# A change to a kernel

A Trainium2 kernel in raw Bass. Each change is traced through the code before it is run; then its result is given, and at the end why.

## The inputs

From the reference program:

~~~python
kernel_name = 'mk_vit_tower_d1_tok_img1024_r4_3bfeac'
~~~

The reference program's inputs, by name, type and shape:

~~~text
x: float32 [16, 4, 128, 256]
L0_tok_w1: float32 [32, 128]
L0_tok_b1: float32 [32]
L0_tok_w2: float32 [512, 32]
L0_tok_b2: float32 [512]
L0_attn_W_qkv: float32 [768, 256]
L0_attn_b_qkv: float32 [768]
L0_attn_W_o: float32 [256, 256]
L0_attn_b_o: float32 [256]
L0_ffn_gate_w: float32 [64, 256]
L0_ffn_gate_bias: float32 [64]
L0_ffn_eg_w: float32 [64, 128, 256]
L0_ffn_eu_w: float32 [64, 128, 256]
L0_ffn_ed_w: float32 [64, 256, 128]
L0_ffn_sg_w: float32 [256, 256]
L0_ffn_su_w: float32 [256, 256]
L0_ffn_sd_w: float32 [256, 256]
~~~

## The kernel

This version passes the check below. Parts that the changes do not touch are left out, as marked.

~~~python
import concourse.bass as bass
from concourse import mybir
from contextlib import ExitStack
F32 = mybir.dt.float32
BF16 = mybir.dt.bfloat16
I32 = mybir.dt.int32
ALU = mybir.AluOpType
ACT = mybir.ActivationFunctionType
AX = mybir.AxisListType.X
SP, PE = mybir.EngineType.SP, mybir.EngineType.PE
P = 128
NB = 16
NG = 4
D = 256
KT = D // P
TOKENS = NB * P
HID = 32
HEADS, HD = 16, 16
GH = 4
NGRP = HEADS // GH
E, INTER, TOPK = 64, 128, 6
# ... lines 22 to 26 left out
SLOTS = E * REGION
ROW = D + 2 * TOPK + 1
W_AT, S_AT, ID_AT = D, D + TOPK, D + 2 * TOPK
NTILES = (TOKENS * TOPK - E) // P + E
U = 8
NT = -(-NTILES // U) * U
RING = 8
NACC = 4
WCOLS = KT * 2 * INTER + D
_at = 0
C_AT = {}
# ... lines 38 to 42 left out
def wait(eng, sem, n):
    if not isinstance(n, int) or n > 0:
        eng.wait_ge(sem, n)
def build(nc, x, w1t, b1, w2t, b2, wqkv, bqk, bv, wo, bo, gate, gbias, sgu, sd, wexp, const, out):
    ds = bass.ds
    slots_dram = nc.dram_tensor("slot_rows", (SLOTS + P, ROW), F32, kind="Internal").ap()
    acc_dram = [nc.dram_tensor(f"acc{a}", (TOKENS + P, D), F32, kind="Internal").ap() for a in range(NACC)]
    with ExitStack() as ctx:
# ... lines 51 to 57 left out
        def c(name, rows=P):
            at, n = C_AT[name]
            return const_sb[0:rows, at:at + n]
# ... lines 61 to 63 left out
        before_b = sb("before_b", [P, P], BF16)
        ones_b = sb("ones_b", [P, P], BF16)
# ... lines 66 to 71 left out
        wqkv_sb = sb("wqkv_sb", [P, KT, 3 * D])
        bqk_sb = sb("bqk_sb", [P, 4])
# ... lines 74 to 76 left out
        gate_sb = sb("gate_sb", [P, KT, E])
# ... lines 78 to 81 left out
        x_sb = sb("x_sb", [P, NB, NG, D])
# ... lines 83 to 88 left out
        h_all = sb("h_all", [P, NB, D])
        st = sb("st", [P, 2, 6])
        mv = sb("mv", [P, 2, 2])
        rs = sb("rs", [P, 4, 2])
        xn = sb("xn", [P, 2, D])
        xnt = sb("xnt", [P, 2, KT, P])
        qt = sb("qt", [P, 2, 2, P])
        kt = sb("kt", [P, 2, 2, P])
        kmask = sb("kmask", [P, 2, HEADS, P])
# ... lines 98 to 102 left out
        ot_sb = sb("ot_sb", [P, NGRP, P])
        rden = sb("rden", [P, HEADS])
        o_sb = sb("o_sb", [P, D])
        ont = sb("ont", [P, KT, P])
        row = sb("row", [P, 2, ROW])
        x2t = sb("x2t", [P, KT, P])
        gth = sb("gth", [P, E])
# ... lines 110 to 119 left out
        sel_b = sb("sel_b", [P, 2, E], BF16)
        selsum = sb("selsum", [P, E], BF16)
# ... lines 122 to 126 left out
        slot_ix = sb("slot_ix", [P, 2, TOPK], I32)
# ... lines 128 to 152 left out
        psS, psT, psO, psA, psX, psC = ps[0:2], ps[2:4], ps[4], ps[5], ps[6], ps[7]
        psG, psU, psD = ps[0:2], ps[2:4], ps[4:6]
        s = {}
        def S(name):
            if name not in s:
                s[name] = sem(name)
            return s[name]
        weights_in = [S(f"weights_in{i}") for i in range(15)]
        const_in = S("const_in")
# ... lines 162 to 172 stand in the diff
                     "t_chain", "t_count", "t_cum", "t_past", "t_rows", "t_rowf", "t_bcast", "tab_ready",
                     "pad_ready", "myslot_ready",
                     "xt_done", "xt_ready", "up_done", "silu_done", "h_ready", "h_turned", "ht_ready",
                     "down_done", "wt_done", "y_ready", "fin_chain", "fin_ready"):
            S(name)
        scattered = [S(f"scattered{i}") for i in range(2)]
# ... lines 179 to 185 left out
        CH = 4 * D
        NCH = TOKENS * D // P // CH
        fin_sb = flat.rearrange("p (i a n) -> p i a n", a=NACC, n=CH)
        block = ctx.enter_context(nc.Block())
# ... lines 190 to 199 stand in the diff
        def tile_loop(eng, step, first, last):
            for t in range(first, U):
                step(0, t, t)
            with eng.Fori(1, NT // U - 1) as i:
                for q in range(U):
                    step(i, q, U * i + q)
            for t in range(NT - U, last + 1):
                step(NT // U - 1, t - (NT - U), t)
        def loaded(src, engine, most):
            why = "the table's making bounds it for any counts"
            _, vals = nc.values_load_multi_w_load_instructions(src, engines=[engine], min_val=0, max_val=max(most),
# ... lines 211 to 214 left out
        def _(sp):
# ... lines 216 to 223 left out
            sp.dma_start(wqkv_sb[:], wqkv).then_inc(weights_in[4], 16)
            sp.dma_start(bqk_sb[:], bqk).then_inc(weights_in[5], 16)
            sp.dma_start(bv_sb[:], bv.to_broadcast([P, D])).then_inc(weights_in[6], 16)
            sp.dma_start(wo_sb[:], wo).then_inc(weights_in[7], 16)
            sp.dma_start(bo_sb[:], bo.to_broadcast([P, D])).then_inc(weights_in[8], 16)
            sp.dma_start(gbias_sb[:], gbias.to_broadcast([P, E])).then_inc(weights_in[9], 16)
            sp.dma_start(gate_sb[:], gate).then_inc(weights_in[10], 16)
# ... lines 231 to 239 left out
            sp.dma_start(slots_dram[SLOTS:SLOTS + P, :], c("pad")).then_inc(acc_zero, 16)
            sp.wait_ge(S("pad_ready"), 1)
            with sp.Fori(0, E // 4) as e:
                for at in loaded(pad_ix[0:1, ds(4 * e, 4)], SP, (SLOTS - P,) * 4):
                    sp.dma_start(slots_dram[ds(at, P), :], c("pad")).then_inc(padded, 16)
            sp.wait_ge(padded, 16 * E)
            sp.wait_ge(acc_zero, 16 * (NACC * 5 + 1))
            for par in range(2):
                sp.wait_ge(scattered[par], 16 * TOPK * NB // 2)
            sp.wait_ge(S("tab_ready"), 4)
            def load_tile(i, q, t):
                wait(sp, S("down_done"), t - RING + 1)
                at, slot, ex, fresh = loaded(tab_i[0:1, ds(t, 1), :].rearrange("p a b -> p (a b)"), SP,
# ... lines 253 to 255 left out
                wait(sp, added[q % NACC], 16 * ((U * i + q - q % NACC) // NACC - 1) if isinstance(i, int)
                     else 16 * (2 * i + q // NACC - 1))
                sp.dma_start(xring[:, q, :], slots_dram[ds(at, P), :]).then_inc(xt_in[q], 16)
# ... lines 259 to 274 left out
                sp.wait_ge(fin_out[k], 16 * NCH // 2)
        @block.gpsimd
        def _(pool):
            nc.gpsimd.memset(zeros, 0.0).then_inc(S("zeros_ready"), 1)
# ... lines 279 to 306 stand in the diff
                pool.wait_ge(S("y_ready"), t + 1)
                wait(pool, added[a], 16 * turn)
                pool.sem_inc(S("pool_step"), 1)
                nc.gpsimd.indirect_dma_start(
                    out=acc_dram[a],
                    out_offset=bass.IndirectOffsetOnAxis(ap=xring[:, q, ID_AT:ID_AT + 1].bitcast(I32), axis=0),
                    in_=y[:, a, :], in_offset=None, compute_op=ALU.add).then_inc(added[a], 16)
            tile_loop(pool, add_tile, 0, NT - 1)
        @block.scalar
        def _(act):
            for j in range(4):
                act.wait_ge(x_in[j], 16)
                for b in range(4 * j, 4 * j + 4, 2):
                    if b:
                        act.wait_ge(S("sum_act"), b // 2)
                    nc.scalar.activation(junk, x_sb[:, b, :, :].rearrange("p g d -> p (g d)"), ACT.Identity,
                                         accum_out=xsum[:, b:b + 1]).then_inc(S("sum_act"), 1)
            act.wait_ge(S("tok_hid"), 1)
            nc.scalar.activation(gel[:, 3, :], gel[:, 2, :], ACT.Tanh, scale=0.7978845608028654).then_inc(
                S("tok_tanh"), 1)
            act.wait_ge(S("tok_shift"), 1)
# ... lines 328 to 337 stand in the diff
                        last = nc.scalar.activation(prob[:, sp, j, :], psS[sp][:, j * P:(j + 1) * P], ACT.Exp,
                                                    bias=nmax[:, sp, j:j + 1], scale=HD ** -0.5)
                    last.then_inc(S("exp_done"), 1)
                def turn(g):
                    n, sp = NGRP * b + g, g % 2
                    act.wait_ge(S("prob_transposed"), n + 1)
# ... lines 344 to 392 stand in the diff
                    wait(act, S("sh_chain"), 2 * (j - 1) + m + 1)
                    nc.scalar.activation(sth[:, m, :], psG[m][:], ACT.Tanh, scale=0.5).then_inc(S("gu_tanh"), 1)
            def tile_step(i, q, t):
                u = t + 1
                if has(u, 0, NT - 1):
                    act.wait_ge(S("xt_done"), u + 1)
                    wait(act, S("up_done"), u - 1)
                    nc.scalar.copy(xt[:, (q + 1) % 2].rearrange("p a k -> p (a k)"),
                                   psT[(q + 1) % 2][:, 0:D]).then_inc(S("xt_ready"), 1)
                if has(t, 0, NT - 1):
                    act.wait_ge(S("up_done"), t + 1)
                    wait(act, S("h_ready"), t - 1)
                    nc.scalar.activation(silu[:, q % 2, :], psS[q % 2][:, 0:INTER], ACT.Silu).then_inc(
                        S("silu_done"), 1)
                if has(t - 1, 0, NT - 1):
                    act.wait_ge(S("h_turned"), t)
                    wait(act, S("down_done"), t - 2)
                    nc.scalar.copy(ht[:, (q + 1) % 2, :], ps[4 + (q + 1) % 2][:, 0:P]).then_inc(S("ht_ready"), 1)
            tile_loop(act, tile_step, -1, NT)
        @block.vector
        def _(dve):
            tok = [0]
            def link(ins, chain, base, count):
                count[0] += 1
                ins.then_inc(S(chain), 1)
                dve.wait_ge(S(chain), base + count[0])
            def start(chain):
                dve.sem_clear(S(chain))
# ... lines 421 to 425 left out
            nc.vector.tensor_copy(before_b[:], c("before"))
# ... lines 427 to 438 left out
            for j in range(4):
                dve.wait_ge(x_in[j], 16)
                for b in range(4 * j + 1, 4 * j + 4, 2):
                    nc.vector.reduce_sum(xsum[:, b:b + 1], x_sb[:, b, :, :].rearrange("p g d -> p (g d)"),
                                         axis=AX).then_inc(S("sum_dve"), 1)
# ... lines 444 to 450 left out
            nc.vector.tensor_tensor(gel[:, 2, :], gel[:, 0, :], gel[:, 1, :], ALU.mult).then_inc(S("tok_hid"), 1)
            dve.wait_ge(S("tok_tanh"), 1)
            nc.vector.scalar_tensor_tensor(out=gel[:, 4, :], in0=gel[:, 3, :], scalar=1.0, in1=gel[:, 0, :],
                                           op0=ALU.add, op1=ALU.mult).then_inc(S("tok_hid"), 1)
# ... lines 455 to 464 left out
            link(nc.vector.tensor_reduce(wsm[:, 1, :], wexpd[:], axis=AX, op=ALU.add), "tok_chain", 0, tok)
            link(nc.vector.reciprocal(wsm[:, 2, :], wsm[:, 1, :]), "tok_chain", 0, tok)
            link(nc.vector.tensor_tensor(wtok[:], wexpd[:], wsm[:, 2, :].unsqueeze(2).to_broadcast([P, NB, NG]),
                                         ALU.mult), "tok_chain", 0, tok)
            def image(t, img):
                return t[:, ds(img, 1), :].rearrange("p a d -> p (a d)")
            def mix(a, g):
                hb = image(h_all, a)
                xg = x_sb[:, ds(a, 1), g, :].rearrange("p a d -> p (a d)")
                wg = wtok[:, ds(a, 1), g:g + 1].rearrange("p a d -> p (a d)")
                if g == 0:
                    dve.sem_clear(S("mix_chain"))
                    nc.vector.tensor_scalar(hb, xg, wg, None, ALU.mult).then_inc(S("mix_chain"), 1)
                    return
# ... lines 479 to 487 stand in the diff
                dve.wait_ge(S("ln_chain"), base + k)
                def done(ins):
                    ins.then_inc(S("ln_chain"), 1)
                if k == 0:
                    done(nc.vector.tensor_scalar(v, mv[:, lo:hi, 1], EPS, None, ALU.add))
                elif k == 1:
                    done(nc.vector.tensor_single_scalar(z.bitcast(I32), v.bitcast(I32), 1, ALU.arith_shift_right))
                elif k == 2:
                    done(nc.vector.tensor_scalar(y.bitcast(I32), z.bitcast(I32), -1.0, float(0x5F3759DF), ALU.mult,
                                                 ALU.add))
                elif k in (3, 8):
                    done(nc.vector.tensor_tensor(r, y, y, ALU.mult))
                elif k in (4, 9):
                    done(nc.vector.tensor_tensor(r, r, v, ALU.mult))
                elif k == 5:
                    done(nc.vector.tensor_scalar(z, r, 0.375, -1.25, ALU.mult, ALU.add))
                elif k == 6:
                    done(nc.vector.tensor_tensor(z, z, r, ALU.mult))
                elif k == 7:
                    done(nc.vector.scalar_tensor_tensor(out=y, in0=z, scalar=1.875, in1=y, op0=ALU.add,
                                                        op1=ALU.mult))
                elif k == 10:
                    done(nc.vector.tensor_scalar(z, r, -0.5, 1.5, ALU.mult, ALU.add))
                elif k == ROOT:
                    done(nc.vector.tensor_tensor(y, y, z, ALU.mult))
            def apply(src, dst, which):
                return nc.vector.tensor_scalar(dst, src, mv[:, which, 0:1], rs[:, 1, which:which + 1],
                                               ALU.subtract, ALU.mult)
            def smax_of(b, g):
                n, sp = NGRP * b + g, g % 2
                dve.wait_ge(S("scores_done"), n + 1)
                nc.vector.tensor_reduce(smax[:, sp, :], psS[sp][:].rearrange("p (a k) -> p a k", a=GH), axis=AX,
                                        op=ALU.max).then_inc(S("max_done"), 1)
            def nmax_of(b, g):
                n, sp = NGRP * b + g, g % 2
                dve.wait_ge(S("max_done"), n + 1)
                wait(dve, S("exp_done"), n - 1)
                nc.vector.tensor_scalar(nmax[:, sp, :], smax[:, sp, :], -HD ** -0.5, None, ALU.mult).then_inc(
                    S("nmax_ready"), 1)
            def v_evac(a, q):
                dve.wait_ge(S("v_done"), a + 1)
                wait(dve, S("pv_done"), NGRP * (a - 1))
                nc.vector.tensor_tensor(vaug[:, q, :, 0:HD], psA[:, 0:D].rearrange("p (h d) -> p h d", d=HD),
                                        bv_sb[:].rearrange("p (h d) -> p h d", d=HD), ALU.add).then_inc(
                    S("v_ready"), 1)
# ... lines 533 to 543 left out
            ROUTE = 12
            def route(d, q, k):
# ... lines 546 to 558 left out
                if k == 1:
                    done(nc.vector.tensor_reduce(gmx[:, 0:EG], score[:].rearrange("p (g e) -> p g e", g=EG),
                                                 axis=AX, op=ALU.max))
# ... lines 562 to 575 left out
                elif k == 8:
                    nc.vector.tensor_scalar(sel_b[:, q, :], topr[:, 0:E], -BIG, None, ALU.is_equal).then_inc(
# ... lines 578 to 588 left out
            def place(d, q, k):
                if k == 0:
                    dve.sem_clear(S("d_chain"))
                    dve.wait_ge(S("pos_done"), d + 1)
                    nc.vector.tensor_tensor(key0[:], psC[:, 0:E], c("ebase"), ALU.add).then_inc(S("key_read"), 1)
                    nc.vector.tensor_tensor(selsum[:], selsum[:], sel_b[:, q, :], ALU.add).then_inc(
                        S("d_chain"), 1)
                elif k == 1:
                    dve.wait_ge(S("key_read"), d + 1)
                    nc.vector.tensor_tensor(key[:], key0[:], sel_b[:, q, :], ALU.mult).then_inc(S("d_chain"), 1)
                elif k == 2:
                    dve.wait_ge(S("d_chain"), 2)
                    nc.vector.max(key8[:], key[:]).then_inc(S("d_chain"), 1)
                elif k == 3:
                    dve.wait_ge(S("d_chain"), 3)
                    nc.vector.tensor_scalar(slot_ix[:, q, :], key8[:, 0:TOPK], 1.0, None, ALU.subtract)
                    nc.vector.tensor_scalar(row[:, q, S_AT:S_AT + TOPK], key8[:, 0:TOPK], 1.0, None, ALU.subtract)
                    for n in range(TOPK):
                        nc.vector.scalar_tensor_tensor(
                            out=wjunk[:, n, :], in0=key[:], scalar=key8[:, n:n + 1], in1=masked[:, q, 0:E],
                            op0=ALU.is_equal, op1=ALU.mult, accum_out=wraw[:, n:n + 1]).then_inc(S("d_chain"), 1)
                elif k == 4:
                    dve.wait_ge(S("d_chain"), 3 + TOPK)
# ... lines 612 to 704 stand in the diff
            dve.wait_ge(S("t_count"), 1)
            lt(nc.vector.tensor_scalar(cnt_i[:, 0:1], psX[0:E, 0:1], float(P - 1), None, ALU.add))
            lt(nc.vector.tensor_single_scalar(cnt_i[:, 1:2], cnt_i[:, 0:1], 7, ALU.arith_shift_right))
            lt(nc.vector.tensor_copy(nt_f[:, 1:2], cnt_i[:, 1:2]))
            nc.vector.tensor_scalar(nt_f[:, 2:3], nt_f[:, 1:2], 0.0, None, ALU.is_gt)
            lt(nc.vector.scalar_tensor_tensor(out=tab[:, 0, 0:E], in0=psX[0:1, E:2 * E], scalar=-1.0,
                                              in1=c("ebase", 1), op0=ALU.add, op1=ALU.add))
# ... lines 712 to 714 left out
            lt(nc.vector.tensor_copy(cum[:], psX[0:E, 0:1]))
# ... lines 716 to 734 left out
            nc.vector.tensor_scalar(myslot[:], psC[:, 0:NT], c("part"), None, ALU.add).then_inc(
                S("myslot_ready"), 1)
            dve.wait_ge(S("myslot_ready"), 1)
            for j in range(4):
                for m in range(2):
                    dve.wait_ge(S("gu_tanh"), 2 * j + m + 1)
                    nc.vector.scalar_tensor_tensor(out=sth[:, m, :], in0=sth[:, m, :], scalar=1.0, in1=psG[m][:],
                                                   op0=ALU.add, op1=ALU.mult).then_inc(S("sh_mul"), 1)
# ... lines 743 to 751 left out
                for n in range(4):
                    hb = h_all[:, 4 * j + n, :]
                    dve.wait_ge(S("shared_done"), 4 * j + n + 1)
                    nc.vector.tensor_tensor(hb, hb, psD[n % 2][:, 0:D], ALU.add).then_inc(S("h2_ready"), 1)
            def tile_step(i, q, t):
# ... lines 757 to 768 left out
                if has(v, 0, NT - 1):
                    dve.wait_ge(S("down_done"), t - 1)
                    dve.wait_ge(S("wt_done"), t - 1)
                    turn = (2 * i + (q - 2) // NACC)
                    wait(dve, added[a], 16 * turn)
                    nc.vector.tensor_scalar(y[:, a, :], ps[6 + q % 2][:, 0:D], wtile[:, a, :], None,
                                            ALU.mult).then_inc(S("y_ready"), 1)
            tile_loop(dve, tile_step, 0, NT + 1)
            for j in range(NCH):
# ... lines 778 to 782 left out
                nc.vector.tensor_tensor(f[0], f[0], f[1], ALU.add).then_inc(S("fin_chain"), 1)
                nc.vector.tensor_tensor(f[2], f[2], f[3], ALU.add).then_inc(S("fin_chain"), 1)
                dve.wait_ge(S("fin_chain"), base + 1)
                nc.vector.tensor_tensor(f[0], f[0], rest, ALU.add).then_inc(S("fin_chain"), 1)
                dve.wait_ge(S("fin_chain"), base + 3)
                nc.vector.tensor_tensor(f[0], f[0], f[2], ALU.add).then_inc(S("fin_ready"), 1)
        @block.tensor
        def _(pe):
            def mm(*a, **k):
                return nc.tensor.matmul(*a, **k)
            def both(dst, lhs, rhs):
                for k in range(KT):
                    last = mm(dst, lhs(k), rhs(k), start=k == 0, stop=k == KT - 1)
                return last
            pe.wait_ge(weights_in[0], 16)
            pe.wait_ge(S("sum_act"), NB // 2)
            pe.wait_ge(S("sum_dve"), NB // 2)
            mm(psA[0:HID, 0:NB], w1_sb[:], xsum[:], start=True, stop=True).then_inc(S("tok_h"), 1)
            pe.wait_ge(weights_in[2], 16)
            pe.wait_ge(S("tok_hid"), 2)
            for g in range(NG):
                last = mm(psA[:, g * NB:(g + 1) * NB], w2_sb[:, g, :], gel[:, 4, :], start=True, stop=True)
            last.then_inc(S("tok_w"), 1)
            for k in (4, 7, 10, 11, 12):
# ... lines 807 to 820 stand in the diff
                    pe.wait_ge(S("exp_done"), n + 1)
                    wait(pe, S("probt_ready"), n - 1)
                    for j in range(GH):
                        last = nc.tensor.transpose(psT[sp][:, j * P:(j + 1) * P], prob[:, sp, j, :], ident)
                    last.then_inc(S("prob_transposed"), 1)
# ... lines 826 to 833 stand in the diff
                    last.then_inc(S("pv_done"), 1)
                def two(dst, src, done):
# ... lines 836 to 901 stand in the diff
                        pe.wait_ge(S("sh_mul"), 2 * (j - 1) + m + 1)
                    else:
                        pe.wait_ge(S("sh_chain"), 2 * (j - 1) + m - 1)
                x4 = x_sb[:, 4 * j:4 * j + 4, 1, :]
                both((psG + psU)[m][:], lambda k: sgu_sb[:, k, m * P:(m + 1) * P],
                     lambda k: x4[:, :, k * P:(k + 1) * P]).then_inc(S("gu_done"), 1)
            def shared_down(j):
                pe.wait_ge(S("sh_chain"), 2 * j + 2)
                for n in range(4):
                    wait(pe, S("h2_ready"), 4 * j + n - 1)
                    both(psD[n % 2][:, 0:D], lambda k: sht[:, j % 2, k, n * P:(n + 1) * P],
                         lambda k: sd_sb[:, k, :]).then_inc(S("shared_done"), 1)
            pe.wait_ge(S("x2t_ready"), 2 * NB)
            pe.wait_ge(S("row_ready"), NB)
            mm(psX[0:E, 0:1], selsum[:], ones_b[:, 0:1], start=True, stop=True)
            mm(psX[0:1, E:2 * E], ones_b[:, 0:1], selsum[:], start=True, stop=True).then_inc(S("t_count"), 1)
            shared_up(0, 0)
            pe.wait_ge(S("t_rows"), 1)
            mm(psX[0:E, 0:1], upto_b[:], nt_b[:], start=True, stop=True).then_inc(S("t_cum"), 1)
            shared_up(0, 1)
            pe.wait_ge(S("t_rows"), 2)
            for k in range(3):
                last = mm(psX[0:1, k * NT:(k + 1) * NT], nt_f[:, k:k + 1], past[:], start=True, stop=True)
            last.then_inc(S("t_past"), 1)
            shared_up(0, 2)
            pe.wait_ge(S("t_rowf"), 1)
            mm(psC[:, 0:NT], ones_f[0:1, :], tab[:, 3, :], start=True, stop=True).then_inc(S("t_bcast"), 1)
# ... lines 929 to 940 left out
            def tile_step(i, q, t):
                u = t + 1
                if has(u, 0, NT - 1):
                    uq = (q + 1) % U
                    turn = i if q < U - 1 else i + 1
                    if isinstance(i, int) and t == -1:
                        turn = 0
                    pe.wait_ge(xt_in[uq], 16 * turn + 16)
                    wait(pe, S("xt_ready"), u - 1)
                    for k in range(KT):
                        last = nc.tensor.transpose(psT[uq % 2][:, k * P:(k + 1) * P],
# ... lines 952 to 978 left out
def kernel(x, L0_tok_w1, L0_tok_b1, L0_tok_w2, L0_tok_b2, L0_attn_W_qkv, L0_attn_b_qkv, L0_attn_W_o, L0_attn_b_o,
# ... lines 980 to 988 left out
    def put(name, v):
        at, n = C_AT[name]
# ... lines 991 to 1025 left out
~~~

## The check

Each version is built for the chip and then run in the instruction-level simulator with its race detector on. The run must end, and the outputs must be finite and agree with the reference within bounds. A version can fail by a data race, a semaphore race, a deadlock, NaN or inf, wrong values, a read of memory that it has not written, or a refusal by the build. The simulator fills memory that was never written with NaN and refuses most reads of bytes that still belong to an earlier tile. The race detector takes semaphore waits and drains, with what follows from them, as order. Queue order serves between TensorE's matmuls and transposes, except in the row-tile case below; on another engine it does not order a compute instruction's write after an earlier compute instruction's read, whatever the distance. It also counts as data races, when nothing orders them, two engines on one PSUM bank and 32-partition quadrant, reads included; two matmuls from different row tiles of one tiling mode into one bank and quadrant; and two Pool instructions in which different Q7 cores both read or both write the same 16 partitions, the cores being counted from each operand's start partition. A wait on an engine's compute instruction covers its earlier compute instructions. Most reads of SBUF or PSUM bytes last written under another tensor's name are refused, padding included.

## Change 1, to the kernel above

~~~diff
--- before.py
+++ after.py
@@ -162,11 +162,11 @@
         x_in = [S(f"x_in{i}") for i in range(4)]
         for name in ("consts_ready", "zeros_ready", "sum_act", "sum_dve", "tok_chain", "tok_hid", "tok_tanh", "tok_h",
                      "tok_w", "tok_shift", "tok_exp", "tok_ready",
-                     "mix_chain", "stats_ready", "ln1_done", "xn_transposed", "xnt_ready", "qk_done",
-                     "qk_ready", "kmask_ready", "v_done", "v_ready",
+                     "mix_chain", "ln1_done", "xn_transposed", "xnt_ready", "qk_done",
+                     "q_ready", "k_ready", "kmask_ready", "v_done", "v_ready",
                      "scores_done", "max_done", "nmax_ready", "exp_done", "prob_transposed", "probt_ready",
                      "pv_done", "ot_ready", "ot_turned", "c2_chain", "o_ready", "o_transposed", "ont_ready",
-                     "bias_added", "proj_done", "h1_ready", "ln_chain", "x2_ready", "x2_transposed", "x2t_ready",
+                     "bias_added", "proj_done", "ln_chain", "x2_ready", "x2_transposed", "x2t_ready",
                      "gate_done", "gate_tanh", "g_chain", "score_read", "sel_ready", "pos_done", "key_read", "d_chain",
                      "pool_step", "gu_done", "gu_tanh", "sh_chain", "sh_mul", "shared_done", "h2_ready",
                      "row_ready",
@@ -190,10 +190,10 @@
         def image_loop(eng, step, first, last):
             for b in range(first, 4):
                 step(b, b % 2)
-            with eng.Fori(2, 7) as i:
+            with eng.Fori(2, 6) as i:
                 for par in range(2):
                     step(2 * i + par, par)
-            for b in range(14, last + 1):
+            for b in range(12, last + 1):
                 step(b, b % 2)
         def has(b, lo=0, hi=NB - 1):
             return not isinstance(b, int) or lo <= b <= hi
@@ -279,28 +279,28 @@
             pool.wait_ge(const_in, 16)
             pool.wait_ge(weights_in[8], 16)
             def step(b, par):
-                d, a = b - 2, b + 1
-                if has(b):
-                    pool.wait_ge(S("ln1_done"), b + 1)
-                    hb = h_all[:, ds(b, 1), :].rearrange("p a d -> p (a d)")
+                v, a, d = b + 1, b + 2, b - 3
+                if has(v):
+                    pool.wait_ge(S("ln1_done"), v + 1)
+                    hb = h_all[:, ds(v, 1), :].rearrange("p a d -> p (a d)")
                     nc.gpsimd.tensor_tensor(hb, hb, bo_sb[:], ALU.add).then_inc(S("bias_added"), 1)
-                if has(a):
-                    q = 1 - par
-                    pool.wait_ge(S("qk_ready"), 4 * a + 4)
-                    wait(pool, S("scores_done"), NGRP * (a - 1))
-                    for m in range(2):
-                        nc.gpsimd.tensor_tensor(
-                            kmask[:, q, 8 * m:8 * m + 8, :],
-                            kt[:, q, m, :].unsqueeze(1).to_broadcast([P, 8, P]),
-                            c("head").unsqueeze(2).to_broadcast([P, 8, P]), ALU.mult).then_inc(S("kmask_ready"), 1)
                 if has(d):
                     pool.wait_ge(S("row_ready"), d + 1)
                     pool.sem_inc(S("pool_step"), 1)
                     for k in range(TOPK):
                         nc.gpsimd.indirect_dma_start(
-                            out=slots_dram, out_offset=bass.IndirectOffsetOnAxis(ap=slot_ix[:, par, k:k + 1], axis=0),
-                            in_=row[:, par, :], in_offset=None).then_inc(scattered[par], 16)
-            image_loop(pool, step, -1, NB + 1)
+                            out=slots_dram,
+                            out_offset=bass.IndirectOffsetOnAxis(ap=slot_ix[:, 1 - par, k:k + 1], axis=0),
+                            in_=row[:, 1 - par, :], in_offset=None).then_inc(scattered[1 - par], 16)
+                if has(a):
+                    pool.wait_ge(S("k_ready"), 2 * a + 2)
+                    wait(pool, S("scores_done"), NGRP * (a - 1))
+                    for m in range(2):
+                        nc.gpsimd.tensor_tensor(
+                            kmask[:, par, 8 * m:8 * m + 8, :],
+                            kt[:, par, m, :].unsqueeze(1).to_broadcast([P, 8, P]),
+                            c("head").unsqueeze(2).to_broadcast([P, 8, P]), ALU.mult).then_inc(S("kmask_ready"), 1)
+            image_loop(pool, step, -2, NB + 2)
             def add_tile(i, q, t):
                 a = q % NACC
                 turn = 2 * i + q // NACC
@@ -328,10 +328,9 @@
             nc.scalar.activation(wexpd[:], wshift[:], ACT.Exp).then_inc(S("tok_exp"), 1)
             act.wait_ge(weights_in[5], 16)
             def step(b, par):
-                a, cc = b + 1, b - 1
-                q = 1 - par
-                def exp(g):
-                    n, sp = NGRP * b + g, g % 2
+                a, cc, d, q = b + 2, b - 1, b - 2, 1 - par
+                def exp(img, g):
+                    n, sp = NGRP * img + g, g % 2
                     act.wait_ge(S("nmax_ready"), n + 1)
                     wait(act, S("prob_transposed"), n - 1)
                     for j in range(GH):
@@ -344,49 +343,58 @@
                     wait(act, S("pv_done"), n - 1)
                     nc.scalar.copy(probt[:, sp].rearrange("p a k -> p (a k)"), psT[sp][:]).then_inc(
                         S("probt_ready"), 1)
-                if has(cc):
-                    act.wait_ge(S("pv_done"), NGRP * (cc + 1))
-                    wait(act, S("ot_turned"), cc)
-                    nc.scalar.copy(ot_sb[:].rearrange("p a k -> p (a k)"), psO[:]).then_inc(S("ot_ready"), 1)
-                if has(b):
-                    exp(0)
-                if has(a):
-                    act.wait_ge(S("xn_transposed"), a + 1)
-                    wait(act, S("v_done"), a - 1)
-                    nc.scalar.copy(xnt[:, q].rearrange("p a k -> p (a k)"), psA[:, 0:D]).then_inc(S("xnt_ready"), 1)
+                def project(m, dst, ready):
+                    nc.scalar.activation(dst[:, par, m % 2, :], psA[:, m * P:(m + 1) * P], ACT.Identity,
+                                         bias=bqk_sb[:, m:m + 1]).then_inc(S(ready), 1)
                 if has(b):
                     turn(0)
-                    exp(1)
+                    exp(b, 1)
+                    turn(1)
+                if has(d):
+                    act.wait_ge(S("x2_transposed"), d + 1)
+                    wait(act, S("gate_done"), d)
+                    nc.scalar.copy(x2t[:].rearrange("p a k -> p (a k)"), psX[:, 0:D]).then_inc(S("x2t_ready"), 1)
                 if has(cc):
                     act.wait_ge(S("o_transposed"), cc + 1)
                     wait(act, S("proj_done"), cc)
                     nc.scalar.copy(ont[:].rearrange("p a k -> p (a k)"), psC[:, 0:D]).then_inc(S("ont_ready"), 1)
-                if has(a):
-                    act.wait_ge(S("qk_done"), a + 1)
+                if has(d):
+                    nc.scalar.copy(x_sb[:, ds(d, 1), 1, :].rearrange("p a d -> p (a d)"), psX[:, 0:D]).then_inc(
+                        S("x2t_ready"), 1)
+                if has(b):
+                    exp(b, 2)
+                if has(a):
+                    act.wait_ge(S("xn_transposed"), a + 1)
+                    wait(act, S("v_done"), a - 1)
+                    nc.scalar.copy(xnt[:, par].rearrange("p a k -> p (a k)"), psA[:, 0:D]).then_inc(
+                        S("xnt_ready"), 1)
+                if has(b):
+                    turn(2)
+                if has(d):
+                    act.wait_ge(S("gate_done"), d + 1)
+                    wait(act, S("score_read"), d)
+                    nc.scalar.activation(gth[:], psX[:, 0:E], ACT.Tanh, scale=0.5).then_inc(S("gate_tanh"), 1)
+                if has(b):
+                    exp(b, 3)
+                if has(a):
+                    act.wait_ge(S("qk_done"), 2 * a + 1)
+                    wait(act, S("kmask_ready"), 2 * (a - 1))
+                    for m in (2, 3):
+                        project(m, kt, "k_ready")
+                if has(b):
+                    turn(3)
+                if has(b + 1):
+                    exp(b + 1, 0)
+                if has(b):
+                    act.wait_ge(S("pv_done"), NGRP * (b + 1))
+                    wait(act, S("ot_turned"), b)
+                    nc.scalar.copy(ot_sb[:].rearrange("p a k -> p (a k)"), psO[:]).then_inc(S("ot_ready"), 1)
+                if has(a):
+                    act.wait_ge(S("qk_done"), 2 * a + 2)
                     wait(act, S("scores_done"), NGRP * (a - 1))
-                    wait(act, S("kmask_ready"), 2 * (a - 1))
-                    for m in range(4):
-                        dst = (qt if m < 2 else kt)[:, q, m % 2, :]
-                        nc.scalar.activation(dst, psA[:, m * P:(m + 1) * P], ACT.Identity,
-                                             bias=bqk_sb[:, m:m + 1]).then_inc(S("qk_ready"), 1)
-                if has(b):
-                    turn(1)
-                if has(cc):
-                    act.wait_ge(S("x2_transposed"), cc + 1)
-                    wait(act, S("gate_done"), cc)
-                    nc.scalar.copy(x2t[:].rearrange("p a k -> p (a k)"), psX[:, 0:D]).then_inc(S("x2t_ready"), 1)
-                    nc.scalar.copy(x_sb[:, ds(cc, 1), 1, :].rearrange("p a d -> p (a d)"), psX[:, 0:D]).then_inc(
-                        S("x2t_ready"), 1)
-                if has(b):
-                    exp(2)
-                    turn(2)
-                    exp(3)
-                    turn(3)
-                if has(cc):
-                    act.wait_ge(S("gate_done"), cc + 1)
-                    wait(act, S("score_read"), cc)
-                    nc.scalar.activation(gth[:], psX[:, 0:E], ACT.Tanh, scale=0.5).then_inc(S("gate_tanh"), 1)
-            image_loop(act, step, -1, NB)
+                    for m in (0, 1):
+                        project(m, qt, "q_ready")
+            image_loop(act, step, -2, NB + 1)
             for j in range(4):
                 for m in range(2):
                     act.wait_ge(S("gu_done"), 4 * j + m + 1)
@@ -479,9 +487,6 @@
                 dve.wait_ge(S("mix_chain"), g)
                 nc.vector.scalar_tensor_tensor(out=hb, in0=xg, scalar=wg, in1=hb, op0=ALU.mult,
                                                op1=ALU.add).then_inc(S("mix_chain"), 1)
-            def stats(src, which, chain, n):
-                dve.wait_ge(S(chain), n)
-                nc.vector.bn_stats(st[:, which, :], src).then_inc(S("stats_ready"), 1)
             ROOT = 11
             def root(k, lo, hi, base):
                 v, y, r, z = (rs[:, n, lo:hi] for n in range(4))
@@ -612,93 +617,97 @@
                     nc.vector.tensor_scalar(row[:, q, W_AT:W_AT + TOPK], wraw[:], tinv[:, q:q + 1], None,
                                             ALU.mult).then_inc(S("row_ready"), 1)
             dve.wait_ge(weights_in[6], 16)
-            def first_norm(a, q):
-                for g in range(NG):
-                    mix(a, g)
-                dve.sem_clear(S("ln_chain"))
-                stats(image(h_all, a), 0, "mix_chain", NG)
-                dve.wait_ge(S("stats_ready"), a + 1)
-                nc.vector.bn_aggr(mv[:, 0, :], st[:, 0, :]).then_inc(S("ln_chain"), 1)
-                for k in range(ROOT + 1):
-                    root(k, 0, 1, 1)
-                dve.wait_ge(S("ln_chain"), ROOT + 2)
-                apply(image(h_all, a), xn[:, q, :], 0).then_inc(S("ln1_done"), 1)
-            first_norm(0, 0)
             def step(b, par):
-                a, cc, d, q = b + 2, b - 1, b - 2, 1 - par
-                if has(b):
-                    smax_of(b, 0)
-                if has(a):
-                    mix(a, 0)
-                if has(b):
-                    nmax_of(b, 0)
-                if has(a):
-                    mix(a, 1)
-                if has(b):
-                    smax_of(b, 1)
-                if has(a):
-                    mix(a, 2)
-                if has(b):
-                    nmax_of(b, 1)
+                a, v, cc, d, e, q = b + 3, b + 1, b - 1, b - 2, b - 3, 1 - par
+                if has(e):
+                    place(e, q, 0)
                 if has(cc):
                     den_of(cc)
-                if has(a):
-                    mix(a, 3)
+                if has(e):
+                    place(e, q, 1)
                 if has(cc):
                     normalise(cc)
+                if has(e):
+                    place(e, q, 2)
+                if has(b):
+                    smax_of(b, 2)
+                if has(e):
+                    place(e, q, 3)
+                if has(b):
+                    nmax_of(b, 2)
+                if has(e):
+                    place(e, q, 4)
+                if has(a):
+                    mix(a, 0)
+                if has(v):
+                    v_evac(v, q)
+                if has(a):
+                    mix(a, 1)
+                if has(b):
+                    smax_of(b, 3)
+                if has(a):
+                    mix(a, 2)
+                if has(b):
+                    nmax_of(b, 3)
+                if has(a):
+                    mix(a, 3)
                 lo, hi = 0 if has(a) else 1, 2 if has(cc) else 1
+                ln = [0]
+                def norm_step(ins):
+                    ins.then_inc(S("ln_chain"), 1)
+                    ln[0] += 1
                 if hi > lo:
                     dve.sem_clear(S("ln_chain"))
+                if has(d):
+                    route(d, par, 0)
                 if has(a):
                     dve.wait_ge(S("mix_chain"), NG)
-                    nc.vector.bn_stats(st[:, 0, :], image(h_all, a)).then_inc(S("ln_chain"), 1)
+                    norm_step(nc.vector.bn_stats(st[:, 0, :], image(h_all, a)))
+                if has(d):
+                    route(d, par, 1)
+                if has(v):
+                    smax_of(v, 0)
+                if has(d):
+                    route(d, par, 2)
+                if has(v):
+                    nmax_of(v, 0)
+                if has(d):
+                    route(d, par, 3)
+                    route(d, par, 4)
                 if has(cc):
                     dve.wait_ge(S("proj_done"), cc + 1)
                     dve.wait_ge(S("bias_added"), cc + 1)
-                    nc.vector.tensor_tensor(image(h_all, cc), image(h_all, cc), psC[:, D:2 * D], ALU.add).then_inc(
-                        S("h1_ready"), 1)
-                    if has(d):
-                        route(d, par, 0)
-                    dve.wait_ge(S("h1_ready"), cc + 1)
-                    if has(a):
-                        dve.wait_ge(S("ln_chain"), 1)
-                    nc.vector.bn_stats(st[:, 1, :], image(h_all, cc)).then_inc(S("ln_chain"), 1)
-                elif has(d):
-                    route(d, par, 0)
-                n = hi - lo
+                    norm_step(nc.vector.tensor_tensor(image(h_all, cc), image(h_all, cc), psC[:, D:2 * D], ALU.add))
+                if has(d):
+                    route(d, par, 5)
+                if has(cc):
+                    dve.wait_ge(S("ln_chain"), ln[0])
+                    norm_step(nc.vector.bn_stats(st[:, 1, :], image(h_all, cc)))
+                if has(d):
+                    route(d, par, 6)
+                at = ln[0]
                 for w in range(lo, hi):
-                    dve.wait_ge(S("ln_chain"), n)
-                    nc.vector.bn_aggr(mv[:, w, :], st[:, w, :]).then_inc(S("ln_chain"), 1)
+                    dve.wait_ge(S("ln_chain"), at)
+                    norm_step(nc.vector.bn_aggr(mv[:, w, :], st[:, w, :]))
+                at = ln[0]
                 for k in range(ROOT + 1):
-                    if has(d):
-                        route(d, par, k + 1)
-                    if n:
-                        root(k, lo, hi, 2 * n)
+                    if has(d) and k + 7 <= ROUTE:
+                        route(d, par, k + 7)
+                    if hi > lo:
+                        root(k, lo, hi, at)
+                    if has(v) and k == 7:
+                        smax_of(v, 1)
+                    if has(v) and k == 9:
+                        nmax_of(v, 1)
                 if has(cc):
-                    dve.wait_ge(S("ln_chain"), 2 * n + ROOT + 1)
+                    dve.wait_ge(S("ln_chain"), at + ROOT + 1)
                     wait(dve, scattered[q], 8 * TOPK * (cc - q))
                     apply(image(h_all, cc), row[:, q, 0:D], 1).then_inc(S("x2_ready"), 1)
                 if has(a):
-                    dve.wait_ge(S("ln_chain"), 2 * n + ROOT + 1)
+                    dve.wait_ge(S("ln_chain"), at + ROOT + 1)
                     wait(dve, S("xn_transposed"), a - 1)
-                    apply(image(h_all, a), xn[:, par, :], 0).then_inc(S("ln1_done"), 1)
-                if has(b):
-                    smax_of(b, 2)
-                    nmax_of(b, 2)
-                if has(b + 1):
-                    v_evac(b + 1, q)
-                if has(d):
-                    place(d, par, 0)
-                if has(b):
-                    smax_of(b, 3)
-                if has(d):
-                    place(d, par, 1)
-                if has(b):
-                    nmax_of(b, 3)
-                if has(d):
-                    for k in range(2, 5):
-                        place(d, par, k)
-            image_loop(dve, step, -1, NB + 1)
+                    apply(image(h_all, a), xn[:, q, :], 0).then_inc(S("ln1_done"), 1)
+            image_loop(dve, step, -3, NB + 2)
             tn = [0]
             def lt(ins):
                 link(ins, "t_chain", 0, tn)
@@ -807,14 +816,16 @@
                 pe.wait_ge(weights_in[k], 16)
             pe.wait_ge(S("consts_ready"), 1)
             def step(b, par):
-                a, cc, d, q = b + 1, b - 1, b - 2, 1 - par
-                def scores(g):
-                    n, sp = NGRP * b + g, g % 2
-                    pe.wait_ge(S("kmask_ready"), 2 * b + 2)
+                a, v, cc, d, e, q = b + 2, b + 1, b - 1, b - 2, b - 3, 1 - par
+                def scores(img, g, p):
+                    n, sp = NGRP * img + g, g % 2
+                    if g == 0:
+                        pe.wait_ge(S("kmask_ready"), 2 * img + 2)
+                        pe.wait_ge(S("q_ready"), 2 * img + 2)
                     wait(pe, S("exp_done"), n - 1)
                     mm(psS[sp][:], ident_b[:], causal_b[:].rearrange("p a k -> p (a k)"), start=True, stop=False)
-                    mm(psS[sp][:], qt[:, par, g // 2, :],
-                       kmask[:, par, GH * g:GH * g + GH, :].rearrange("p a k -> p (a k)"),
+                    mm(psS[sp][:], qt[:, p, g // 2, :],
+                       kmask[:, p, GH * g:GH * g + GH, :].rearrange("p a k -> p (a k)"),
                        start=False, stop=True).then_inc(S("scores_done"), 1)
                 def turn(g):
                     n, sp = NGRP * b + g, g % 2
@@ -826,8 +837,9 @@
                 def pv(g):
                     n, sp = NGRP * b + g, g % 2
                     pe.wait_ge(S("probt_ready"), n + 1)
-                    pe.wait_ge(S("v_ready"), b + 1)
-                    wait(pe, S("ot_ready"), b)
+                    if g == 0:
+                        pe.wait_ge(S("v_ready"), b + 1)
+                        wait(pe, S("ot_ready"), b)
                     for j in range(GH):
                         last = mm(psO[32 * j:32 * j + 32, g * P:(g + 1) * P], vaug[:, par, GH * g + j, :],
                                   probt[:, sp, j, :], start=True, stop=True)
@@ -836,66 +848,74 @@
                     for k in range(KT):
                         last = nc.tensor.transpose(dst[:, k * P:(k + 1) * P], src[:, k * P:(k + 1) * P], ident)
                     last.then_inc(S(done), 1)
-                if has(b):
-                    scores(0)
-                    scores(1)
+                def project(which):
+                    for m in which:
+                        last = both(psA[:, m * P:(m + 1) * P], lambda k: wqkv_sb[:, k, m * P:(m + 1) * P],
+                                    lambda k: xnt[:, par, k, :])
+                    last.then_inc(S("qk_done"), 1)
+                if has(e):
+                    pe.wait_ge(S("sel_ready"), e + 1)
+                    mm(psC[:, 0:E], before_b[:], sel_b[:, q, :], start=True, stop=False)
+                    mm(psC[:, 0:E], ones_b[:], selsum[:], start=False, stop=True).then_inc(S("pos_done"), 1)
+                if has(b):
+                    turn(0)
                 if has(cc):
                     pe.wait_ge(S("ot_ready"), cc + 1)
-                    wait(pe, S("gate_tanh"), cc)
+                    wait(pe, S("gate_tanh"), cc - 1)
                     for g in range(NGRP):
                         last = nc.tensor.transpose(psX[:, g * P:(g + 1) * P], ot_sb[:, g, :], ident)
                     last.then_inc(S("ot_turned"), 1)
+                if has(b):
+                    scores(b, 2, par)
+                    pv(0)
+                if has(v):
+                    wait(pe, S("q_ready"), 2 * v + 2)
+                    both(psA[:, 0:D], lambda k: xnt[:, q, k, :], lambda k: wqkv_sb[:, k, 2 * D:3 * D]).then_inc(
+                        S("v_done"), 1)
+                if has(d):
+                    pe.wait_ge(S("x2_ready"), d + 1)
+                    wait(pe, S("o_ready"), cc + 1 if not isinstance(cc, int) else min(cc + 1, NB))
+                    two(psX, row[:, par, :], "x2_transposed")
+                if has(b):
+                    turn(1)
+                    scores(b, 3, par)
+                if has(cc):
+                    pe.wait_ge(S("o_ready"), cc + 1)
+                    wait(pe, S("key_read"), e + 1)
+                    two(psC, o_sb, "o_transposed")
+                if has(b):
+                    pv(1)
                 if has(a):
                     pe.wait_ge(S("ln1_done"), a + 1)
                     wait(pe, S("v_ready"), a)
-                    two(psA, xn[:, q, :], "xn_transposed")
-                if has(b):
-                    turn(0)
-                if has(cc):
-                    pe.wait_ge(S("o_ready"), cc + 1)
-                    wait(pe, S("key_read"), cc - 1)
-                    two(psC, o_sb, "o_transposed")
-                if has(b):
-                    pv(0)
-                if has(a):
-                    pe.wait_ge(S("xnt_ready"), a + 1)
-                    for m in range(4):
-                        last = both(psA[:, m * P:(m + 1) * P], lambda k: wqkv_sb[:, k, m * P:(m + 1) * P],
-                                    lambda k: xnt[:, q, k, :])
-                    last.then_inc(S("qk_done"), 1)
+                    two(psA, xn[:, par, :], "xn_transposed")
+                if has(d):
+                    pe.wait_ge(S("x2t_ready"), 2 * d + 2)
+                    both(psX[:, 0:E], lambda k: x2t[:, k, :], lambda k: gate_sb[:, k, :]).then_inc(
+                        S("gate_done"), 1)
+                if has(b):
+                    turn(2)
+                if has(v):
+                    scores(v, 0, q)
+                if has(b):
+                    pv(2)
                 if has(cc):
                     pe.wait_ge(S("ont_ready"), cc + 1)
+                    wait(pe, S("x2_ready"), cc)
                     both(psC[:, D:2 * D], lambda k: ont[:, k, :], lambda k: wo_sb[:, k, :]).then_inc(
                         S("proj_done"), 1)
-                if has(b):
-                    scores(2)
-                    turn(1)
-                    pv(1)
-                    scores(3)
-                if has(d):
-                    pe.wait_ge(S("sel_ready"), d + 1)
-                    wait(pe, S("h1_ready"), d + 2 if not isinstance(d, int) else min(d + 2, NB))
-                    mm(psC[:, 0:E], before_b[:], sel_b[:, par, :], start=True, stop=False)
-                    mm(psC[:, 0:E], ones_b[:], selsum[:], start=False, stop=True).then_inc(S("pos_done"), 1)
-                if has(cc):
-                    pe.wait_ge(S("x2_ready"), cc + 1)
-                    two(psX, row[:, q, :], "x2_transposed")
-                if has(b):
-                    turn(2)
-                    pv(2)
-                if has(a):
-                    pe.wait_ge(S("qk_ready"), 4 * a + 4)
-                    both(psA[:, 0:D], lambda k: xnt[:, q, k, :], lambda k: wqkv_sb[:, k, 2 * D:3 * D]).then_inc(
-                        S("v_done"), 1)
+                if has(a):
+                    pe.wait_ge(S("xnt_ready"), a + 1)
+                    project((2, 3))
                 if has(b):
                     turn(3)
-                if has(cc):
-                    pe.wait_ge(S("x2t_ready"), 2 * cc + 2)
-                    both(psX[:, 0:E], lambda k: x2t[:, k, :], lambda k: gate_sb[:, k, :]).then_inc(
-                        S("gate_done"), 1)
+                if has(v):
+                    scores(v, 1, q)
                 if has(b):
                     pv(3)
-            image_loop(pe, step, -1, NB + 1)
+                if has(a):
+                    project((0, 1))
+            image_loop(pe, step, -2, NB + 2)
             def shared_up(j, m):
                 if j:
                     if m < 2:
~~~

### Trace

1. Hunks in order.
 - Semaphore names: `stats_ready`, `h1_ready` and `qk_ready` go; `q_ready` and `k_ready` come.
 - `image_loop`: `Fori(2, 6)`, tail from 12.
 - Pool: v=b+1, a=b+2, d=b-3; touches `h_all`, `kmask`, `slot_ix`, `row`, `scattered`.
 - ACT: a=b+2, d=b-2. K and Q projections are separated and `exp(b + 1, 0)` moves early; touches psA, psX, psC, psO, psT, psS.
 - DVE: `stats` removed; step body reordered with a=b+3, v=b+1, e=b-3; `ln_chain` is counted by `ln[0]`; `first_norm` gone.
 - PE: a=b+2, v=b+1, e=b-3; `qk_done` now counts two per image; new waits on `q_ready`, `o_ready`, `x2_ready`, `key_read`.

2. Loop ranges. Steps `first..3` are unrolled, the Fori has i=2..5 and gives b=4..11, and the tail starts at 12. For b=4..11, DVE a=b+3 spans 7..14 and e spans 1..8, both inside 0..15. `has()` returns True for symbolic b without harm. PE and Pool run -2..18, so e reaches 15 at b=18; DVE runs -3..18; ACT runs -2..17, so d reaches 15. Every image is covered. Parity of b=-3 is 1 in Python, so q=0 and image 0 lands in `xn[:, 0]`, which PE at b=-2 reads as `xn[:, par]` with par=0. These agree.

3. Does the prologue start without deadlock?
 - DVE b=-3 mixes image 0 and gives `ln1_done` 1.
 - PE b=-2 waits `ln1_done` 1, and `v_ready` 0 is no wait. It transposes to psA[:,0:256].
 - ACT b=-2 copies `xnt` and gives `xnt_ready` 1.
 - PE projects and gives `qk_done` 1 and 2. ACT gives `k_ready` 2, then `q_ready` 2. Pool gives `kmask_ready` 2.
 - PE b=-1 runs V(0) after `q_ready` 2, then needs `ln1_done` 2, which DVE b=-2 gives. Then come scores(0,0) and scores(0,1).
 - DVE b=-1 does `v_evac(0)`, then `smax_of(0, 0)` on `scores_done` 1. ACT does `exp(0, 0)` on `nmax_ready` 1.
 No cycle appears.

4. psC in a middle step, b=5. `pos_done` for e=2 is written to psC[:,0:E], while DVE may still be reading psC[:, D:2D] for image 3 from step 4. Is that read ordered? PE waits `sel_ready` 3, raised by route 8 of image 2 in DVE step 4. Route 8 is issued at k=1 of the root loop, after the psC add. A wait on a later DVE instruction covers it. `o_transposed` then waits `key_read` 3, so the key0 read has ended. The projection waits `ont_ready`, so the ACT read of psC has ended. This bank closes.

5. psX in step b=5. The ot transpose of image 4 waits `gate_tanh` 3, i.e. images 0..2, the last being d of step 4. The x2 transpose waits `o_ready` 5, after DVE's reads in normalisation. The gate matmul waits `x2t_ready` 2d+2, after both ACT copies. The next psX write waits for the tanh. Closed.

6. psA carries the split change. PE now runs
 `project((2, 3))`, then `turn(3)`, `scores(v, 1, q)`, `pv(3)`, then `project((0, 1))`.
 `project` itself contains no wait and ends in `.then_inc(S("qk_done"), 1)`. ACT has `act.wait_ge(S("qk_done"), 2 * a + 1)` and then reads `psA[:, m * P:(m + 1) * P]` for m=2,3. One psA partition is 512 fp32, one 2 KiB bank, so columns 0..255 (Q) and 256..511 (K) share it. Does anything hold the Q matmuls until ACT has finished reading K?

7. Middle trip, b=5, a=7. Before `project((0, 1))`, PE runs `pv(3)`, which waits `probt_ready` 24. On ACT, K `project(m, kt, "k_ready")` is issued before `turn(3)`, which raises `probt_ready` 24. The wait covers the earlier ACT reads of psA. The suspicion closes for b ≥ 0.

8. First trip, b=-2, a=0, v=-1. `has(b)` and `has(v)` are both false, so `turn(3)`, `scores(v, 1, q)` and `pv(3)` do not exist. PE runs `pe.wait_ge(S("xnt_ready"), a + 1)`, K matmuls into psA[:,256:512] with `qk_done` 1, then at once Q matmuls into psA[:,0:256] with `qk_done` 2. ACT passes `qk_done >= 1` and its other wait, `kmask_ready` at 2*(0-1), is absent. It reads psA[:,256:384] and psA[:,384:512] on all 128 partitions. PE waits on no `k_ready`, `q_ready` or later ACT event between the two projections. The ACT read waits for only the first increment. TensorE's write and ScalarE's read of bank psA, all four quadrants, are unordered.

9. Second trip, b=-1, a=1, v=0. Only `scores(0, 1, q)` stands between them; n=1 and `exp_done` at 0 is no wait. The earlier scores(0,0) waits `kmask_ready` 2 and `q_ready` 2, both of image 0. The K reads of image 1 are not covered. The same conflict occurs again. The Trainium skill's PSUM page states that collisions go by bank and quadrant, even at disjoint columns, so using different columns does not separate the two accesses.

10. Did the removed form have this? Before, all four m were written before the single `qk_done` increment, and ACT waited for that one. V then waited `qk_ready` 4a+4. The split dropped that separation and relied on `pv(3)`, which the prologue lacks.

11. Remaining places.
 - `ln_chain`: with both norms, the sequence is stats 1, add 2, wait 2, stats 3, aggr 4 and 5, root base 5. Root k waits 5+k, and apply waits 5+12. The count matches `at + ROOT + 1`.
 - `row[:, q]` for cc is guarded by `scattered[q]` at 8*TOPK*(cc-q), which for cc=4, q=0 is 192 = 16*6*2, images 0 and 2. That fits.
 - `kt` reuse waits `kmask_ready` 2(a-1), covering image a-2 in the same parity.
 - `qt` reuse waits `scores_done` 4(a-1), covering image a-2.
 Some route and normalisation lines are left out; nothing printed there fails earlier.

12. Weighing. No deadlock or build refusal emerges. The psA overlap at b=-2 lies in the first attention work of the kernel and lacks ordering on every schedule; it repeats at b=-1. The expected first failure is a data race on the psA bank between the Q matmuls and ACT's K evacuation.

Verdict before the run: it fails with a data race (chance of passing: 4 in 100).

### Result

The version failed with a data race.

~~~text
PsumBankConflict: PSUM bank conflict (core 0): Activation READ(ps5) and the earlier PE WRITE(ps5) both use PSUM bank 5, partitions 0-31, and nothing orders them: the earlier instruction is PE instruction #15 and engine Activation is only synchronized with PE instructions through #11.
Prior Instruction I-4539 :  PE Matmult out=[dt.float32@ps5_set+128:[[512, 128], [1, 128]]] in=[dt.float32@xnt_set+128:[[512, 128], [1, 128]], dt.float32@wqkv_sb_set+896:[[1536, 128], [1, 128]]] start_tensor_calc=False stop_tensor_calc=True tile_size=(128, 128) tile_position=(0, 0)  update:S[qk_done]++1
Current Instruction I-1548 : ACT Activation wait:S[qk_done]>=1 out=[dt.float32@kt_set:[[512, 128], [1, 128]]] in=[dt.float32@ps5_set+256:[[512, 128], [1, 128]], dt.float32@bqk_sb_set+2:[[4, 128], [1, 1]], 1, 0] func=ActivationFunctionType.Identity  update:S[k_ready]++1
~~~

## Trying a fix

Steps 8 and 9 found it: `ps5` is psA. PE #15 is the last Q matmul (m=1, `ps5_set+128`), ACT reads K at `ps5_set+256` on `qk_done` >= 1, synchronized only through #11. Missing is a PE wait on `k_ready` before `project((0, 1))`.

~~~diff
--- before.py
+++ after.py
@@ -915,4 +915,5 @@
                     pv(3)
                 if has(a):
+                    pe.wait_ge(S("k_ready"), 2 * a + 2)
                     project((0, 1))
             image_loop(pe, step, -2, NB + 2)
~~~

Both K activations of image a raise `k_ready` to 2a+2, so the Q matmuls start after both psA reads, also at b=-2 and b=-1. ACT needs only `qk_done` 2a+1 and older kmask work for them, so no cycle arises; for b >= 0 `pv(3)` already implies the wait. The later q_ready and v_ready waits close psA's other handovers. The remaining risk is a second fault in left-out route or normalisation lines. Chance of passing: 86 in 100.

The patched version passed the check.

The run confirms that the wait clears the check, which found no second fault in the left-out lines either; the patched version was not run on a chip. It cures the fault and gives up only the overlap of Q matmuls with K reads at b = -2 and -1. In the forecast, "ACT needs only" is too narrow: for b >= 0 the K activations also follow `exp(b, 3)` and its waits, which earlier PE work serves. Its sentence on psA's other handovers leaves out `xnt_ready`, which holds the K matmuls until ACT has copied `xnt` out of psA.

## Why change 1 failed

Two engines on one bank and quadrant need order even at disjoint columns: the check counts by bank and quadrant, and the Trainium skill's PSUM page states that disjoint columns collide too. Before the change, ACT waited for the one `qk_done` increment after all four projections, so no Q matmul of that image could still run. A chip can be harmed too: accesses that overlap in time raise `PSUM_COLLISION`, and colliding reads mostly return wrong data.

The trace in hindsight. Step 8 decided it, and the run named its pair. Step 1 wrongly lists the `key_read` wait on PE as new: it stood there before with the same count, since `cc - 1` and `e + 1` are both b - 2. Step 7 rightly limited the protection to b ≥ 0. Step 9's second conflict, image 1 at b = -1, was not reached by the failing run; in the patched version the new wait demands `k_ready` 4 there. The pass also supports steps 3 to 5 and 11, which found no deadlock and no other race in psC, psX, `ln_chain`, `kt` or `qt`. Step 11 left the hidden route and normalisation lines open; the pass settles them for the check.

To carry over. When one completion count for a PSUM bank is split so that a reader starts before the bank's last matmuls, check that those matmuls, where they share a quadrant with the read, wait for that reader, directly or through other waits, in the prologue trips too, where guarded code such as `pv(3)` that supplied the order is absent.
